# Graph attention over two edge lists, then a gated four-expert feed-forward stage

A Trainium2 kernel in raw Bass, and a series of changes to it. Each change is traced through the code, then its result is given.

The kernel sorts the edges of two graphs, `gnn` and `ffn`, into slots: in `placing` the tensor engine counts one-hot rows into PSUM, the scalar engine copies the running count, the vector engine computes slot numbers and Pool scatters the edges' sources to those slots of `slot_dram`. The walks then gather source rows into a ring, weigh them by exponentials and sum them, in the two `gnn` walks on the tensor engine, and projections run over pairs of 128-node tiles. The expert stage runs `up` and `down` matmuls around a Gelu, stores outputs to `y_dram`, and the vector engine mixes them with gates in `mixed`. Every order between engines is a hand-counted semaphore. `Line` numbers an engine's own instructions, so that a later one can wait for an earlier one on the same engine.

## The inputs

The reference program's inputs, by name, type and shape:

~~~text
x: float32 [6250, 256]
src: int32 [106250]
dst: int32 [106250]
L0_gnn_W1: float32 [256, 256]
L0_gnn_al1: float32 [4, 64]
L0_gnn_ar1: float32 [4, 64]
L0_gnn_b1: float32 [256]
L0_gnn_W2: float32 [256, 256]
L0_gnn_al2: float32 [4, 64]
L0_gnn_ar2: float32 [4, 64]
L0_gnn_b2: float32 [256]
L0_ffn_W_gat: float32 [256, 16]
L0_ffn_att_src: float32 [4, 4]
L0_ffn_att_dst: float32 [4, 4]
L0_ffn_b_gat: float32 [16]
L0_ffn_ln_gamma: float32 [16]
L0_ffn_ln_beta: float32 [16]
L0_ffn_W1: float32 [4, 256, 512]
L0_ffn_b1: float32 [4, 512]
L0_ffn_W2: float32 [4, 512, 256]
L0_ffn_b2: float32 [4, 256]
L0_ffn_edge_index: int32 [2, 131072]
~~~

## The kernel

This version passes the check below. Parts that the changes do not touch are left out, as marked.

~~~python
import concourse.bass as bass
from concourse import mybir
from contextlib import ExitStack
FP = mybir.dt.float32
BF = mybir.dt.bfloat16
I32 = mybir.dt.int32
U32 = mybir.dt.uint32
ALU = mybir.AluOpType
ACT = mybir.ActivationFunctionType
X = mybir.AxisListType.X
P = 128
NODES = 6250
TILES = 50
PAIRS = TILES // 2
SLOTS = TILES * P
DUMMY = SLOTS
HEADS = 4
DIM = 256
CHUNKS = 8
GROUP = CHUNKS * P
E_GNN, E_FFN = 106250, 131072
GROUPS = {"gnn": 104, "ffn": 128}
ROUNDS = 4
STEPS = 4
STEP_COLS = 264
MAX_STEPS = P * STEP_COLS
FILL = 64
BIG_KEY = 8191
NONE = -1.0e30
EPS = 1e-5
EXPERTS, HID = 4, 512
FCH = HID // P
def width(d):
    return HEADS * (d + 1)
class Line:
    def __init__(self, eng, sem, spare):
        self.eng, self.sem, self.spare, self.at, self.k, self.per = eng, sem, spare, 0, None, 0
    def put(self, ins):
        ins.then_inc(self.sem, 1)
        self.at += 1
        return self.at
    def need(self, mark):
        self.eng.wait_ge(self.sem, mark if self.k is None else self.k * self.per + mark)
    def __call__(self, ins):
        self.need(self.put(ins))
    def hold(self, ins):
        self(ins)
        self.eng.sem_inc(self.spare, 1)
    def enter(self, k, per):
        assert self.k is None
        self.k, self.per, self.base = k, per, self.at
    def leave(self, trips):
        assert self.at - self.base == self.per, (self.at, self.base, self.per)
        self.k = None
        self.at = self.base + self.per * trips if trips is not None else None
    def settle(self):
        self.need(self.at)
def build(nc, t, out):
    ctx = ExitStack()
    with ctx:
        def sb(name, shape, dt=FP):
            return ctx.enter_context(nc.sbuf_tensor(name, shape, dt))
        def dram(name, shape, dt=FP):
            return nc.dram_tensor(name, shape, dt, kind="Internal").ap()
        sems = {}
        def S(name):
            if name not in sems:
                sems[name] = ctx.enter_context(nc.semaphore(name))
            return sems[name]
# ... lines 70 to 78 left out
        def bodies(eng, L):
            most = MAX_STEPS // STEPS - 1
            g = layers[L]["g"]
            n = eng.value_load(counts[g][0:1, 0:1], min_val=least_bodies[g], max_val=most)
            if L == "gnn1":
                return 0, n
            if L == "gnn2":
                return n, n
            return eng.value_load(counts["gnn"][0:1, 0:1], min_val=least_bodies["gnn"], max_val=most) * 2, n
        def tile_sem(kind, i):
            return S(f"tile_{kind}{i}")
        def tile_base(name, kind):
            names, each = tile_uses[kind]
            return names.index(name) * each + (16 if kind == "out" else 0)
# ... lines 93 to 98 left out
        def list_base(g, kind):
            return 0 if g == "gnn" else list_adds[kind]
        def hold(eng, sem, value):
            eng.wait_ge(sem, value)
            eng.sem_inc(S("spare_" + eng_name[id(eng)]), 1)
        eng_name = {}
        G = ["gnn", "ffn"]
# ... lines 106 to 148 left out
        ACT_RANKS = {"gnn": 28, "ffn": 34}
        HIST_BODIES = GROUPS["ffn"] // STEPS
        KEY_BODIES = 2
        DVE_RANK_BODIES = TILES - ACT_RANKS["ffn"]
        ACT_RANK_BODIES = ACT_RANKS["ffn"] // 2
# ... lines 154 to 176 left out
        def carve(cols_fp, dt=FP):
            a = at[0]
            at[0] += cols_fp
            v = region[:, a:a + cols_fp]
            return v if dt == FP else v.bitcast(dt)
        MG = max(GROUPS.values()) * CHUNKS
# ... lines 183 to 198 left out
        same = [carve(GROUP // 2, BF).rearrange("p (j c) -> p j c", c=P) for _ in range(2)]
        count_sb = [carve(TILES) for _ in range(CHUNKS)]
        pick = carve(CHUNKS * TILES)
        found = carve(CHUNKS)
        ints = [carve(CHUNKS, I32) for _ in range(5)]
# ... lines 204 to 214 left out
        tb = carve(TILES + 1)
        keyT = carve(P)
        maxdeg = carve(1)
        steps_i = carve(1, I32)
        steps_f = carve(1)
        steps_b = carve(P)
        total_i = carve(1, I32)
        assert at[0] <= 12600, at[0]
        keyB = big2[:, 0:SLOTS]
        rank_parts = sums_f[:, 0:STEPS * TILES].rearrange("p (q t) -> p q t", q=STEPS)
        spread, in_tile = (big2[:, SLOTS + n * TILES * TILES:SLOTS + (n + 1) * TILES * TILES].rearrange("p (n t) -> p n t", t=TILES)
                           for n in range(2))
        w1_sb = region[:, 0:EXPERTS * 2 * HID].rearrange("p (e k f) -> p e k f", e=EXPERTS, k=2)
        w2_sb = region[:, 4096:4096 + EXPERTS * FCH * DIM].rearrange("p (e f n) -> p e f n", e=EXPERTS, f=FCH)
        hT = [region[:, 8192 + e * HID:8192 + (e + 1) * HID].rearrange("p (f n) -> p f n", f=FCH) for e in range(EXPERTS)]
        y_keep = [region[:, 8192 + EXPERTS * HID + h * 2 * DIM:8192 + EXPERTS * HID + (h + 1) * 2 * DIM] for h in range(2)]
        y_back = [region[:, j * EXPERTS * DIM:(j + 1) * EXPERTS * DIM] for j in range(4)]
        yacc, yout = ([prod_all[:, i, r, 0:DIM] for i in range(2)] for r in range(2))
        bank = [ctx.enter_context(nc.psum_tensor(f"bank{b}", [P, 512], FP)) for b in range(8)]
        run_ps = bank[0][:, 0:TILES]
        hist_ps = bank[7][:, 0:TILES]
        layers = {
            "gnn1": dict(g="gnn", d=64, sums=big1, ring=ring, row=row, al=vecs[:, 0, :], ar=vecs[:, 1, :]),
# ... lines 238 to 240 left out
        def tile_cols():
            return er[:, 0:TILES]
        block = ctx.enter_context(nc.Block())
        @block.sync
        def _(sp):
# ... lines 246 to 253 left out
            sp.dma_start(wgat[:, :, :], t["L0_ffn_W_gat"].rearrange("(k p) n -> p k n", p=P)).then_inc(cst, 16)
            sp.dma_start(b2rows[:, :, :], t["L0_ffn_b2"].rearrange("(o e) n -> o e n", o=1)).then_inc(cst, 16)
            with nc.allow_non_contiguous_dma(reason="a bias column per hidden chunk, 8 KB in all"):
                sp.dma_start(b1cols[:, :], t["L0_ffn_b1"].rearrange("e (f p) -> p (e f)", p=P)).then_inc(cst, 16)
# ... lines 258 to 267 left out
            def lows_out(g):
                ng = GROUPS[g]
                sp.wait_ge(S("list_lo_ready"), list_base(g, "lo_ready") + 1)
                sp.dma_start(lo_dram[g].rearrange("(g p j) -> p g j", p=P, j=CHUNKS),
                             lo_b[:, 0:ng * CHUNKS].rearrange("p (g j) -> p g j", j=CHUNKS)).then_inc(S("list_lo_out"), 16)
                sp.wait_ge(S("list_lo_out"), list_base(g, "lo_out") + 16)
            def keys(g):
                sp.wait_ge(S("list_keyT_ready"), list_base(g, "keyT_ready") + 1)
                sp.dma_start(key_dram[g].rearrange("(t p) -> t p", p=P), keyT[0:TILES, :]).then_inc(S("list_key_out"), 16)
                sp.wait_ge(S("list_key_out"), list_base(g, "key_out") + 16)
                sp.dma_start(keyB, key_dram[g].partition_broadcast(P)).then_inc(S("list_keyB_in"), 16)
            def before_placing(g):
                sp.wait_ge(S("list_counts_ready"), list_base(g, "counts_ready") + 1)
                fills = sp.value_load(counts[g][0:1, 1:2], min_val=2, max_val=MAX_STEPS // FILL)
                view = slot_dram[g].rearrange("(k p f) o -> k p (f o)", p=P, f=FILL * ROUNDS)
                with sp.Fori(0, fills) as k:
                    sp.dma_start(view[bass.ds(k, 1), :, :].rearrange("k p f -> (k p) f"), dummy[:, :]).then_inc(S(g + "_filled"), 16)
                lows = lo_dram[g].rearrange("(g n) -> g n", n=GROUP)
                for i in range(2):
                    sp.dma_start(lo_row[i], lows[i:i + 1, :].to_broadcast([P, GROUP])).then_inc(S(f"list_row_in{i}"), 16)
                sp.wait_ge(S("list_order_out"), list_base(g, "order_out") + 16 * TILES)
                with nc.allow_non_contiguous_dma(reason="6400 numbers"):
                    sp.dma_start(order[g][:, 0:TILES], order_dram[g].rearrange("(t p) c -> p (t c)", p=P)).then_inc(S("list_order_in"), 16)
            def placing(g):
                ng = GROUPS[g]
                lows = lo_dram[g].rearrange("(g n) -> g n", n=GROUP)
                with sp.Fori(0, ng // 2 - 1) as k:
                    for i in range(2):
                        hold(sp, S(f"list_row_used{i}"), list_base(g, "row_used") + k + 1)
                        sp.dma_start(lo_row[i], lows[bass.ds(2 * k + (2 + i), 1), :].to_broadcast([P, GROUP])).then_inc(S(f"list_row_in{i}"), 16)
                    for i in range(2):
                        hold(sp, S(f"list_slot_out{i}"), list_base(g, "slot_out") + k * (16 * CHUNKS) + 16 * CHUNKS)
                        sp.sem_inc(S(f"list_slot_free{i}"), 1)
                sp.wait_ge(S("list_step_tiles"), list_base(g, "step_tiles") + 1)
                sp.dma_start(step_dram[g].rearrange("(p f) -> p f", p=P), step_i).then_inc(S("list_steps_out"), 16)
            def walk(L):
                c = layers[L]
                g = c["g"]
                sp.wait_ge(S("list_slots_done"), list_base(g, "slots_done") + 1)
                slots = slot_dram[g].rearrange("(s p r) o -> s p (r o)", p=P, r=2 * ROUNDS)
                tiles = step_dram[g].rearrange("(s c) -> s c", c=2)
                def load_sources(h, s):
                    sp.dma_start(idx[h][:, :], slots[s, :, :].rearrange("s p r -> (s p) r")).then_inc(S(f"walk_idx_in{h}"), 16)
                def load_tiles(h, s):
                    sp.dma_start(tid[h][:, :], tiles[s, :]).then_inc(S(f"walk_tid_in{h}"), 16)
                if L == "gnn2":
                    sp.wait_ge(S("gnn1_walked"), 1)
                for h in range(2):
                    load_sources(h, slice(h, h + 1))
                    load_tiles(h, slice(h, h + 1))
                done, n = bodies(sp, L)
                with sp.Fori(0, n) as k:
                    for h in range(2):
                        for s in (2 * h, 2 * h + 1):
                            hold(sp, S(f"walk_rows_in{s}"), (done + k) * (16 * ROUNDS) + 16 * ROUNDS)
                        load_sources(h, bass.ds(2 * k + (2 + h), 1))
                        hold(sp, S(f"walk_tid_read{h}"), done + k + 1)
                        load_tiles(h, bass.ds(2 * k + (2 + h), 1))
                for h in range(2):
                    hold(sp, S(f"walk_idx_in{h}"), (done + n) * 16 + 16 * (phase_of[L] + 1))
                    hold(sp, S(f"walk_tid_in{h}"), (done + n) * 16 + 16 * (phase_of[L] + 1))
            lists_in("gnn")
            lows_out("gnn")
# ... lines 331 to 335 left out
            walk("gnn1")
            before_placing("ffn")
            walk("gnn2")
            placing("ffn")
            sp.wait_ge(S("list_scattered"), list_base("ffn", "scattered") + 1)
            sp.dma_start(w1_sb, t["L0_ffn_W1"].rearrange("e (k p) f -> p e k f", p=P)).then_inc(S("experts_in"), 16)
            sp.dma_start(w2_sb, t["L0_ffn_W2"].rearrange("e (f p) n -> p e f n", p=P)).then_inc(S("experts_in"), 16)
            walk("ffn")
            sp.wait_ge(S("experts_done"), 1)
            def outputs_in(j, tile):
                sp.dma_start(y_back[j], y_dram[tile, :, :].rearrange("t p n -> (t p) n")).then_inc(S(f"y_in{j}"), 16)
            for j in range(4):
                outputs_in(j, slice(j, j + 1))
            with sp.Fori(0, TILES // 4 - 1) as k:
                for j in range(4):
                    hold(sp, S(f"y_used{j}"), k + 1)
                    outputs_in(j, bass.ds(4 * k + (4 + j), 1))
            for j in range(2):
                sp.wait_ge(S(f"y_used{j}"), TILES // 4)
                outputs_in(j, slice(TILES - 2 + j, TILES - 1 + j))
        @block.gpsimd
        def _(pool):
            eng_name[id(pool)] = "pool"
            line = Line(pool, S("pool_line"), S("spare_pool"))
            line(pool.iota(iota_i[:, :], [[1, P]], base=0, channel_multiplier=0))
            line(pool.iota(part_i[:, :], [[0, 1]], base=0, channel_multiplier=1))
            line(pool.iota(nkey_i[:, :], [[-P, TILES]], base=BIG_KEY, channel_multiplier=-1))
            line(pool.memset(dummy[:, :], DUMMY))
            pool.sem_inc(S("iotas"), 1)
# ... lines 365 to 367 left out
            for i, n in enumerate(["gnn1", "gnn2"]):
                pool.dma_start(table[n][DUMMY:DUMMY + 1, :], dummy_row[:, :]).then_inc(tile_sem("out", i), 16)
            def gather(tile, tab, index, sem):
                pool.indirect_dma_start(tile, None, tab, bass.IndirectOffsetOnAxis(ap=index.bitcast(U32), axis=0)).then_inc(sem, 16)
            def scatter(tab, index, tile, sem, bound=None):
                kw = {} if bound is None else dict(bounds_check=bound, oob_is_err=False)
                pool.indirect_dma_start(tab, bass.IndirectOffsetOnAxis(ap=index.bitcast(U32), axis=0), tile, None, **kw).then_inc(sem, 16)
            def ordering(g):
                pool.wait_ge(S("list_ranked"), list_base(g, "ranked") + 1)
                for n in range(TILES):
                    scatter(order_dram[g], rank_i[:, n:n + 1], node_no[:, n:n + 1], S("list_order_out"))
            def placing(g):
                pool.wait_ge(S("list_counts_ready"), list_base(g, "counts_ready") + 1)
                fills = pool.value_load(counts[g][0:1, 1:2], min_val=2, max_val=MAX_STEPS // FILL)
                hold(pool, S(g + "_filled"), fills * 16)
                with pool.Fori(0, GROUPS[g] // 2) as k:
                    for i in range(2):
                        hold(pool, S(f"list_placed{i}"), list_base(g, "placed") + k + 1)
                        for j in range(CHUNKS):
                            scatter(slot_dram[g], slot_st[i][:, j:j + 1], src_st[i][:, j:j + 1], S(f"list_slot_out{i}"),
                                    MAX_STEPS * ROUNDS * P - 1)
                for i in range(2):
                    pool.wait_ge(S(f"list_slot_out{i}"), list_base(g, "slot_out") + 16 * CHUNKS * GROUPS[g] // 2)
                pool.sem_inc(S("list_scattered"), 1)
                pool.wait_ge(S("list_steps_out"), list_base(g, "steps_out") + 16)
                pool.sem_inc(S("list_slots_done"), 1)
            def walk(L):
                c = layers[L]
                g = c["g"]
                done, n = bodies(pool, L)
                with pool.Fori(0, n) as k:
                    for s in range(STEPS):
                        if s % 2 == 0:
                            hold(pool, S(f"walk_idx_in{s // 2}"), (done + k) * 16 + 16 * (phase_of[L] + 1))
                        hold(pool, S(f"walk_rows_free{s}"), done + k + (phase_of[L] + 1))
                        for r in range(ROUNDS):
                            gather(c["ring"][s][:, r, :], table[L], idx[s // 2][:, (s % 2) * ROUNDS + r:(s % 2) * ROUNDS + r + 1],
                                   S(f"walk_rows_in{s}"))
            def tiles_loop(name, source, target, tiles_out, bound=None, ahead=2):
# ... lines 407 to 429 left out
                for i in range(2):
                    pool.wait_ge(tile_sem("out", i), tile_base(name, "out") + 16 * PAIRS)
            ordering("gnn")
            placing("gnn")
# ... lines 434 to 445 left out
        def _(act):
            eng_name[id(act)] = "act"
            act_line = Line(act, S("act_line"), S("spare_act"))
            def rank_tile(n, keys=slice(0, SLOTS), to=rank):
                return act.activation(junk_act[:, keys], keyB[:, keys], ACT.Sign, bias=neg_key[:, n], accum_out=to[:, n])
            def ranking(g):
# ... lines 452 to 456 left out
            def placing(g):
                with act.Fori(0, GROUPS[g] // 2) as k:
                    for i in range(2):
                        for j in range(CHUNKS):
                            act.wait_ge(S("list_counted"), list_base(g, "counted") + (k * 2 + i) * CHUNKS + (j + 1))
                            act.activation(count_sb[j], run_ps, ACT.Copy).then_inc(S("list_copied"), 1)
            def probabilities(b, s):
                act.wait_ge(S(f"walk_scores{s}"), b + 1)
                act.activation(eprob[s][:, :, :], escore[s][:, :, :], ACT.Exp).then_inc(S(f"walk_probs{s}"), 1)
# ... lines 466 to 494 left out
            def walk(L):
                done, n = bodies(act, L)
                with act.Fori(0, n) as k:
                    for s in range(STEPS):
                        probabilities(done + k, s)
            def roots(name, k):
                for i in range(2):
                    act.wait_ge(tile_sem("var", i), tile_base(name, "var") + (k + 1))
                    act.activation(rstd[i][:, 0:1], mv[i][:, 1:2], ACT.Sqrt, bias=eps_col[:, :]).then_inc(tile_sem("std", i), 1)
            def exponentials(name, k):
                for i in range(2):
                    act.wait_ge(tile_sem("neg", i), tile_base(name, "neg") + (k + 1))
                    act.activation(tmp2[i][:, :], tmp2[i][:, :], ACT.Exp).then_inc(tile_sem("exp", i), 1)
            def copies(name, k):
                for i in range(2):
                    hold(act, tile_sem("T", i), tile_base(name, "T") + (k + 1))
                    act.activation(xnT[i][:, :, :], bank[i][:, 0:DIM].rearrange("p (k n) -> p k n", k=2), ACT.Copy).then_inc(tile_sem("T_copied", i), 1)
                    if name == "projf":
                        act.activation(big2[:, bass.ds(k * 512 + i * DIM, DIM)], bank[i][:, 0:DIM], ACT.Copy).then_inc(S("expert_in_kept"), 1)
            def projection(name, front):
                front(name, 0)
                with act.Fori(0, PAIRS - 1) as k:
                    copies(name, k)
                    front(name, k + 1)
                copies(name, PAIRS - 1)
# ... lines 520 to 531 left out
            act.sem_inc(S("y_kept"), EXPERTS)
            def hidden(k, e):
                act.wait_ge(S("hidden"), k * EXPERTS + (e + 1))
                act.wait_ge(S("expert_out"), k * EXPERTS + (e + 1))
                for f in range(FCH):
                    a = act.activation(hT[e][:, f, :], bank[e][:, f * P:(f + 1) * P], ACT.Gelu,
                                       bias=b1cols[:, e * FCH + f:e * FCH + f + 1])
                a.then_inc(S("gelued"), 1)
            def keep(k, e):
                act.wait_ge(S("expert_out"), k * EXPERTS + (e + 1 + EXPERTS))
                act.activation(y_keep[e // 2][:, (e % 2) * DIM:(e % 2 + 1) * DIM], bank[4 + e][:, 0:DIM], ACT.Copy).then_inc(S("y_kept"), 1)
            def store(k, h):
                act.wait_ge(S("y_kept"), k * EXPERTS + (2 * h + 2 + EXPERTS))
                act.dma_start(y_dram[bass.ds(k, 1), :, 2 * h * DIM:(2 * h + 2) * DIM].rearrange("t p n -> (t p) n"), y_keep[h]).then_inc(S(f"y_out{h}"), 16)
            def late_half(k):
                keep(k, 2)
                keep(k, 3)
                store(k, 1)
            def tile(k, first=False):
                for e in range(EXPERTS):
                    hidden(k, e)
                probabilities(done + k, 0)
                if not first:
                    late_half(k + (-1))
                    hold(act, S("y_out0"), k * 16)
                probabilities(done + k, 1)
                keep(k, 0)
                probabilities(done + k, 2)
                keep(k, 1)
                store(k, 0)
                probabilities(done + k, 3)
                hold(act, S("y_out1"), k * 16) if not first else None
# ... lines 564 to 578 left out
        def _(pe):
            eng_name[id(pe)] = "pe"
            pe.wait_ge(S("consts"), 1)
            def hist_edge(first):
                return pe.matmul(hist_ps, zero_b[:, :], zero_b[:, 0:TILES], start=first, stop=not first, skip_group_check=True)
            def hist_group(g, k, i):
                pe.wait_ge(S(f"list_hot_ready{i}"), list_base(g, "hot_ready") + k * 2 + 2)
                for j in range(CHUNKS):
                    m = pe.matmul(hist_ps, one_lo[i][:, j, :], one_hi[i][:, j, :], start=False, stop=False, skip_group_check=True)
                m.then_inc(S(f"list_hot_used{i}"), 1)
            def keys(g):
                pe.wait_ge(S("list_key_ready"), list_base(g, "key_ready") + 1)
                pe.transpose(bank[5][0:TILES, 0:P], key, ident[:, :]).then_inc(S("list_keyT"), 1)
            def before_placing(g):
                pe.wait_ge(S("list_maxT"), list_base(g, "maxT") + 1)
                pe.transpose(bank[5][0:TILES, 0:P], base, ident[:, :]).then_inc(S("list_maxT_ps"), 1)
                pe.wait_ge(S("list_steps_ready"), list_base(g, "steps_ready") + 1)
                pe.matmul(bank[6][:, 0:TILES + 1], steps_b[0:TILES, :], before[0:TILES, 0:TILES + 1], start=True, stop=True).then_inc(S("list_tb"), 1)
            def placing(g):
                ng = GROUPS[g]
                if g == "ffn":
                    pe.wait_ge(S("fin2_done"), 1)
                pe.wait_ge(S("list_base_ready"), list_base(g, "base_ready") + 1)
                pe.matmul(run_ps, ident[:, :], base, start=True, stop=False, skip_group_check=True).then_inc(S("list_counted"), 1)
                def pairs(k, i):
                    chunk = lo_T[i].rearrange("p (q j) -> p j q", j=CHUNKS)
                    pe.wait_ge(S(f"list_loT{i}"), list_base(g, "loT") + k + 1)
                    for j in range(CHUNKS):
                        m = pe.matmul(bank[3 + 2 * i + j // 4][:, (j % 4) * P:(j % 4 + 1) * P], chunk[:, j, :], chunk[:, j, :],
                                      start=True, stop=True)
                    m.then_inc(S(f"list_same_ps{i}"), 1)
                def count(k, i):
                    chunk = lo_T[i].rearrange("p (q j) -> p j q", j=CHUNKS)
                    pe.wait_ge(S(f"list_hot2_ready{i}"), list_base(g, "hot2_ready") + k * 4 + 4)
                    for j in range(CHUNKS):
                        c = (k * 2 + i) * CHUNKS + (j + 1)
                        pe.wait_ge(S("list_copied"), list_base(g, "copied") + c)
                        pe.matmul(run_ps, one_lo[i][:, j, :], one_hi[i][:, j, :], start=False, stop=False, skip_group_check=True).then_inc(S("list_counted"), 1)
                        look = bank[1 + i][:, j * TILES:(j + 1) * TILES]
                        pe.matmul(look, chunk[:, j, :], count_sb[j], start=True, stop=False, skip_group_check=True)
                        m = pe.matmul(look, same[i][:, j, :], one_hi[i][:, j, :], start=False, stop=True, skip_group_check=True)
                    m.then_inc(S(f"list_looked{i}"), 1)
                pairs(0, 0)
                with pe.Fori(0, ng // 2 - 1) as k:
                    for i in range(2):
                        count(k, i)
                        pairs(k + i, 1 - i)
                last_pair = ng // 2 - 1
                count(last_pair, 0)
                pairs(last_pair, 1)
                count(last_pair, 1)
            def walk(L):
                done, n = bodies(pe, L)
                w = width(64)
                def step(b, s):
                    pe.wait_ge(S(f"walk_rows_free{s}"), b + (phase_of[L] + 2))
                    pe.wait_ge(S("walk_added"), b * STEPS + (s + 1 + 2 * phase_of[L]))
                    for r in range(ROUNDS):
                        m = pe.matmul(bank[s % 2][:, 0:w], ident[:, :], prod[s % 2][:, r, :], start=(r == 0), stop=(r == ROUNDS - 1))
                    m.then_inc(S("walk_summed"), 1)
                if L == "gnn1":
                    hist_edge(True)
                    with pe.Fori(0, HIST_BODIES) as k:
                        for s in range(STEPS):
                            step(k, s)
                            hist_group("ffn", k * 2 + s // 2, s % 2)
                    hist_edge(False).then_inc(S("list_hist_done"), 1)
                    keys("ffn")
                    with pe.Fori(0, n - HIST_BODIES) as k:
                        for s in range(STEPS):
                            step(k + HIST_BODIES, s)
                else:
                    with pe.Fori(0, n) as k:
                        for s in range(STEPS):
                            step(done + k, s)
            def project(name, w, cols):
                def transposes(k):
                    for i in range(2):
                        pe.wait_ge(tile_sem("xn", i), tile_base(name, "xn") + (k + 1))
                        for h in range(2):
                            m = pe.transpose(bank[i][:, h * P:(h + 1) * P], xn[i][:, h * P:(h + 1) * P], ident[:, :])
                        m.then_inc(tile_sem("T", i), 1)
                def products(k):
                    for i in range(2):
                        pe.wait_ge(tile_sem("T_copied", i), tile_base(name, "T_copied") + (k + 1))
                        for h in range(2):
                            m = pe.matmul(bank[2 + i][:, 0:cols], xnT[i][:, h, :], w(h), start=(h == 0), stop=(h == 1))
                        m.then_inc(tile_sem("feat", i), 1)
                transposes(0)
                with pe.Fori(0, PAIRS - 1) as k:
                    products(k)
                    transposes(k + 1)
                    for i in range(2):
                        hold(pe, tile_sem("out_ready", i), tile_base(name, "out_ready") + (k + 1))
                products(PAIRS - 1)
                for i in range(2):
                    pe.wait_ge(tile_sem("out_ready", i), tile_base(name, "out_ready") + PAIRS)
            hist_edge(True)
            with pe.Fori(0, GROUPS["gnn"] // 2) as k:
                for i in range(2):
                    hist_group("gnn", k, i)
            hist_edge(False).then_inc(S("list_hist_done"), 1)
            keys("gnn")
            before_placing("gnn")
            placing("gnn")
            pe.wait_ge(S("constants_loaded"), 16 * 16)
            project("proj1", lambda h: wpair[:, 0, h, :], DIM)
            walk("gnn1")
            before_placing("ffn")
            project("proj2", lambda h: wpair[:, 1, h, :], DIM)
            walk("gnn2")
            placing("ffn")
            project("projf", lambda h: wgat[:, h, :], 16)
            pe.wait_ge(S("experts_in"), 32)
            pe.wait_ge(S("expert_in_kept"), TILES)
            pe.sem_inc(S("expert_out"), EXPERTS)
            def up(k, e):
                pe.wait_ge(S("gelued"), k * EXPERTS + (e + 1))
                for f in range(FCH):
                    for h in range(2):
                        m = pe.matmul(bank[e][:, f * P:(f + 1) * P], w1_sb[:, e, h, f * P:(f + 1) * P],
                                      big2[:, bass.ds(k * DIM + h * P, P)], start=(h == 0), stop=(h == 1))
                m.then_inc(S("hidden"), 1)
            def down(k, e):
                pe.wait_ge(S("gelued"), k * EXPERTS + (e + 1 + EXPERTS))
                pe.wait_ge(S("y_kept"), k * EXPERTS + (e + 1))
                y = bank[4 + e][:, 0:DIM]
                for f in range(FCH):
                    pe.matmul(y, hT[e][:, f, :], w2_sb[:, e, f, :], start=(f == 0), stop=False)
                pe.matmul(y, ones_row[:, :], b2rows[:, e, :], start=False, stop=True).then_inc(S("expert_out"), 1)
            def tile(k, first=False):
                for e in range(EXPERTS):
                    up(k, e)
                if not first:
                    for e in (2, 3):
                        down(k + (-1), e)
                for e in (0, 1):
                    down(k, e)
            tile(0, True)
            with pe.Fori(0, TILES - 1) as k:
                tile(k + 1)
            for e in (2, 3):
                down(TILES - 1, e)
        @block.vector
        def _(dve):
            eng_name[id(dve)] = "dve"
            line = Line(dve, S("dve_line"), S("spare_dve"))
            V = nc.vector
            dve.wait_ge(S("iotas"), 1)
            line(V.tensor_copy(iota_f[:, :], iota_i[:, :]))
            line(V.tensor_copy(iota_b[:, :], iota_i[:, :]))
            line(V.tensor_copy(part_f[:, :], part_i[:, :]))
# ... lines 731 to 734 left out
            line(V.memset(eps_col[:, :], EPS))
            line(V.memset(ones_row[:, :], 1.0))
            for r, w in ((dummy_row, width(64)), (dummy_row_f, width(4))):
                line(V.memset(r[:, 0:w], 0.0))
# ... lines 739 to 767 left out
            def hist_group(g, k, i):
                dve.wait_ge(S(f"list_hot_used{i}"), list_base(g, "hot_used") + k + 1)
                one_hots(g, i, k, one_lo, one_hi, S(f"list_hot_ready{i}"))
            def keys(g):
# ... lines 772 to 779 left out
                dve.sem_inc(S("list_keyT_ready"), 1)
            def rank_tile(n, keys=slice(0, SLOTS), to=rank):
                return V.tensor_scalar(junk[:, keys], keyB[:, keys], key[:, n], None, ALU.is_gt, ALU.add, accum_out=to[:, n])
            def before_placing(g):
# ... lines 784 to 823 left out
            def placing(g):
                ng = GROUPS[g]
                for i in range(2):
                    dve.sem_inc(S(f"list_looked{i}"), 1)
                    dve.sem_inc(S(f"list_slot_free{i}"), 1)
                def first(k, i):
                    dve.wait_ge(S(f"list_looked{i}"), list_base(g, "looked") + k + 1)
                    dve.wait_ge(S(f"list_row_in{i}"), list_base(g, "row_in") + k * 16 + 16)
                    V.tensor_scalar(lo_T[i], lo_row[i], part_f[:, :], None, ALU.is_equal).then_inc(S(f"list_loT{i}"), 1)
                    one_hots(g, i, k, one_lo, one_hi, S(f"list_hot2_ready{i}"))
                    dve.wait_ge(S(f"list_loT{i}"), list_base(g, "loT") + k + 1)
                    dve.sem_inc(S(f"list_row_used{i}"), 1)
                def second(k, i):
                    dve.wait_ge(S(f"list_same_ps{i}"), list_base(g, "same_ps") + k + 1)
                    for h in range(2):
                        V.tensor_tensor(same[i][:, 4 * h:4 * h + 4, :], bank[3 + 2 * i + h][:, :].rearrange("p (j c) -> p j c", c=P),
                                        before[:, :].unsqueeze(1).to_broadcast([P, 4, P]), ALU.mult).then_inc(S(f"list_hot2_ready{i}"), 1)
                def place(k, i):
                    c = bass.ds((2 * k + i) * CHUNKS, CHUNKS)
                    dve.wait_ge(S(f"list_looked{i}"), list_base(g, "looked") + k + 2)
                    line(V.tensor_tensor(pick.rearrange("p (j c) -> p j c", j=CHUNKS), bank[1 + i][:, 0:CHUNKS * TILES].rearrange("p (j c) -> p j c", j=CHUNKS),
                                         one_hi[i], ALU.mult))
                    line(V.tensor_reduce(found, pick.rearrange("p (j c) -> p j c", j=CHUNKS), X, ALU.add))
                    a = line.put(V.tensor_scalar(ints[0], found, float(P), None, ALU.mult))
                    line.need(a)
                    b = line.put(V.tensor_scalar(ints[3], ints[0], 10, None, ALU.arith_shift_right))
                    c1 = line.put(V.tensor_scalar(ints[1], ints[0], 127, 3, ALU.bitwise_and, ALU.logical_shift_left))
                    c2 = line.put(V.tensor_scalar(ints[2], ints[0], 7, 7, ALU.arith_shift_right, ALU.bitwise_and))
                    line.need(b)
                    b = line.put(V.tensor_tensor(ints[4], ints[3], off_f[:, c], ALU.add))
                    line.need(c2)
                    c1 = line.put(V.tensor_tensor(ints[1], ints[1], ints[2], ALU.bitwise_or))
                    line.need(b)
                    b = line.put(V.tensor_scalar(ints[3], ints[4], 10, None, ALU.logical_shift_left))
                    dve.wait_ge(S(f"list_slot_free{i}"), list_base(g, "slot_free") + k + 1)
                    line.put(V.tensor_tensor(src_st[i], src_i[:, c], src_i[:, c], ALU.max))
                    line.need(b)
                    line(V.tensor_tensor(slot_st[i], ints[3], ints[1], ALU.bitwise_or))
                    dve.sem_inc(S(f"list_placed{i}"), 1)
                first(0, 0)
                second(0, 0)
                with dve.Fori(0, ng // 2 - 1) as k:
                    line.enter(k, 2 * 11)
                    for i in range(2):
                        first(k + i, 1 - i)
                        place(k, i)
                        second(k + i, 1 - i)
                    line.leave(ng // 2 - 1)
                last_pair = ng // 2 - 1
                first(last_pair, 1)
                place(last_pair, 0)
                second(last_pair, 1)
                place(last_pair, 1)
                line(V.memset(step_acc, 0.0))
                line(V.tensor_scalar(step_f, iota_f[:, 0:1].to_broadcast([P, STEP_COLS]), 0.0, None, ALU.mult))
                line(V.tensor_scalar(step_f[:, 0:P], iota_f[:, :], 0.0, None, ALU.add))
                line(V.tensor_scalar(step_f[:, P:2 * P], iota_f[:, :], float(P), None, ALU.add))
                line(V.tensor_scalar(step_f[:, 2 * P:STEP_COLS], iota_f[:, 0:STEP_COLS - 2 * P], float(2 * P), None, ALU.add))
                line(V.tensor_scalar(steps_f, part_f[:, :], float(STEP_COLS), None, ALU.mult))
                line(V.tensor_scalar(step_f, step_f, steps_f, None, ALU.add))
                for n_ in range(1, TILES):
                    line(V.scalar_tensor_tensor(step_acc, step_f, tb[:, n_:n_ + 1], step_acc, ALU.is_ge, ALU.add))
                line(V.tensor_copy(step_i, step_acc))
                dve.sem_inc(S("list_step_tiles"), 1)
            def walk(L):
# ... lines 889 to 894 left out
                done, n = bodies(dve, L)
                mine = Line(dve, S(L + "_line"), S("spare_dve"))
                on_pe = L != "ffn"
                if on_pe:
# ... lines 899 to 928 left out
                    def weigh(s):
                        dve.wait_ge(S(f"walk_probs{s}"), done + k + 1)
                        pr = prod[s % 2][:, :, 0:w].rearrange("p r (h d) -> p r h d", h=HEADS)
                        V.tensor_tensor(pr, rg[s][:, :, 0:w].rearrange("p r (h d) -> p r h d", h=HEADS),
                                        eprob[s][:, 0:ROUNDS, :].unsqueeze(3).to_broadcast([P, ROUNDS, HEADS, d + 1]), ALU.mult).then_inc(S(f"walk_rows_free{s}"), 1)
                    def total(s):
                        return sums[:, bass.ds(tiles[s] * w, w)]
                    def rescale(s):
                        tot = total(s).rearrange("p (h d) -> p h d", h=HEADS)
                        return mine.put(V.tensor_tensor(tot, tot, eprob[s][:, ROUNDS, :].unsqueeze(2).to_broadcast([P, HEADS, d + 1]), ALU.mult))
# ... lines 939 to 1004 left out
            def index(name, g, k, i):
                hold(dve, tile_sem("out", i), tile_base(name, "out") + k * 16)
                line.hold(V.tensor_copy(gi[i][:, :], order[g][:, bass.ds(2 * k + i, 1)]))
                dve.sem_inc(tile_sem("index", i), 1)
            def by_turns(parts):
                while parts:
                    parts = [p for p in parts if next(p, StopIteration) is not StopIteration]
            def index_in(name, g, k, i, first=False):
                c = slice(i, i + 1) if first else bass.ds(2 * k + (2 + i), 1)
                V.tensor_copy(gi_in[i][:, :], order[g][:, c]).then_inc(tile_sem("index_in", i), 1)
            def norm(name, g, k, i):
# ... lines 1016 to 1032 left out
                if name == "projf":
                    V.tensor_tensor(big1[:, bass.ds((2 * k + i) * DIM, DIM)], xt[i], xt[i], ALU.max).then_inc(tile_sem("x_free", i), 1)
                else:
                    dve.sem_inc(tile_sem("x_free", i), 1)
# ... lines 1037 to 1065 left out
            def later(turns, part):
                for _ in range(turns):
                    yield True
                yield from part
# ... lines 1070 to 1121 left out
            def first_gather(name, g):
                for i in range(2):
                    index_in(name, g, None, i, True)
            def last_gather(name):
                for i in range(2):
                    dve.wait_ge(tile_sem("x_in", i), tile_base(name, "x_in") + 16 * PAIRS + 16)
            lists("gnn")
            with dve.Fori(0, GROUPS["gnn"] // 2) as k:
# ... lines 1130 to 1164 left out
            for i in range(2):
                dve.wait_ge(tile_sem("out", i), tile_base("fin2", "out") + 16 * PAIRS)
            dve.sem_inc(S("fin2_done"), 1)
            placing("ffn")
# ... lines 1169 to 1188 left out
            def cols(v):
                return v.unsqueeze(2).to_broadcast([P, TILES, 16])
# ... lines 1191 to 1225 left out
            line(V.tensor_tensor(g3, g3, mean.unsqueeze(2).to_broadcast([P, TILES, EXPERTS]), ALU.mult))
            def mixed(k, q, pair, i):
                j = 2 * q + i
                dve.wait_ge(S(f"y_in{j}"), k * 16 + 16)
                for e in range(EXPERTS):
                    gate = gates[:, bass.ds((2 * pair + i) * EXPERTS + e, 1)]
# ... lines 1232 to 1237 left out
                    else:
                        index("mix", "ffn", pair, i)
                        yield
                        V.scalar_tensor_tensor(yout[i], part, gate, prev, ALU.mult, ALU.add).then_inc(tile_sem("out_ready", i), 1)
                dve.wait_ge(tile_sem("out_ready", i), tile_base("mix", "out_ready") + pair + 1)
                dve.sem_inc(S(f"y_used{j}"), 1)
            with dve.Fori(0, TILES // 4) as k:
# ... lines 1245 to 1250 left out
NAMES = ["x", "gnn_src", "gnn_dst", "ffn_src", "ffn_dst", "L0_gnn_W1", "L0_gnn_al1", "L0_gnn_ar1", "L0_gnn_b1",
         "L0_gnn_W2", "L0_gnn_al2", "L0_gnn_ar2", "L0_gnn_b2", "L0_ffn_W_gat", "L0_ffn_att_src", "L0_ffn_att_dst",
         "L0_ffn_b_gat", "L0_ffn_ln_gamma", "L0_ffn_ln_beta", "L0_ffn_W1", "L0_ffn_b1", "L0_ffn_W2", "L0_ffn_b2"]
def kernel(**inputs):
# ... lines 1255 to 1258 left out
    def padded(a, n, fill):
        a = np.asarray(a)
        return np.concatenate([a, np.full((n - a.shape[0],) + a.shape[1:], fill, a.dtype)])
# ... lines 1262 to 1271 left out
    for n in NAMES:
        v = np.ascontiguousarray(a[n])
        arrays[f"in_{n}"] = v
        aps[n] = nc.dram_tensor(f"in_{n}", v.shape, mb.dt.from_np(v.dtype), kind="ExternalInput").ap()
    out = nc.dram_tensor("result", (NODES, DIM), mb.dt.float32, kind="ExternalOutput").ap()
# ... lines 1277 to 1280 left out
~~~

## The check

Each version is built for the chip and then run in the instruction-level simulator with its race detector on. The run must end, and the outputs must be finite and agree with the reference within bounds. A version can fail by a data race (a PSUM bank conflict among them), a semaphore race, a deadlock, NaN or inf, wrong values, a read of memory that it has not written, or a refusal by the build. The simulator fills memory that was never written with NaN and refuses most reads of bytes that still belong to an earlier tile.

## Change 1, to the kernel above

~~~diff
--- before.py
+++ after.py
@@ -600,32 +600,34 @@
                     pe.wait_ge(S("fin2_done"), 1)
                 pe.wait_ge(S("list_base_ready"), list_base(g, "base_ready") + 1)
                 pe.matmul(run_ps, ident[:, :], base, start=True, stop=False, skip_group_check=True).then_inc(S("list_counted"), 1)
-                def pairs(k, i):
-                    chunk = lo_T[i].rearrange("p (q j) -> p j q", j=CHUNKS)
-                    pe.wait_ge(S(f"list_loT{i}"), list_base(g, "loT") + k + 1)
-                    for j in range(CHUNKS):
-                        m = pe.matmul(bank[3 + 2 * i + j // 4][:, (j % 4) * P:(j % 4 + 1) * P], chunk[:, j, :], chunk[:, j, :],
-                                      start=True, stop=True)
-                    m.then_inc(S(f"list_same_ps{i}"), 1)
-                def count(k, i):
-                    chunk = lo_T[i].rearrange("p (q j) -> p j q", j=CHUNKS)
-                    pe.wait_ge(S(f"list_hot2_ready{i}"), list_base(g, "hot2_ready") + k * 4 + 4)
+                def pair(k, i, j):
+                    chunk = lo_T[i].rearrange("p (q j) -> p j q", j=CHUNKS)[:, j, :]
+                    if j == 0:
+                        pe.wait_ge(S(f"list_loT{i}"), list_base(g, "loT") + (k + 1))
+                    m = pe.matmul(bank[3 + 2 * i + j // 4][:, (j % 4) * P:(j % 4 + 1) * P], chunk, chunk, start=True, stop=True)
+                    if j == CHUNKS - 1:
+                        m.then_inc(S(f"list_same_ps{i}"), 1)
+                def count(k, i, following=None):
+                    lows = lo_T[i].rearrange("p (q j) -> p j q", j=CHUNKS)
+                    pe.wait_ge(S(f"list_hot2_ready{i}"), list_base(g, "hot2_ready") + (k * 4 + 4))
                     for j in range(CHUNKS):
                         c = (k * 2 + i) * CHUNKS + (j + 1)
                         pe.wait_ge(S("list_copied"), list_base(g, "copied") + c)
                         pe.matmul(run_ps, one_lo[i][:, j, :], one_hi[i][:, j, :], start=False, stop=False, skip_group_check=True).then_inc(S("list_counted"), 1)
                         look = bank[1 + i][:, j * TILES:(j + 1) * TILES]
-                        pe.matmul(look, chunk[:, j, :], count_sb[j], start=True, stop=False, skip_group_check=True)
+                        pe.matmul(look, lows[:, j, :], count_sb[j], start=True, stop=False, skip_group_check=True)
                         m = pe.matmul(look, same[i][:, j, :], one_hi[i][:, j, :], start=False, stop=True, skip_group_check=True)
-                    m.then_inc(S(f"list_looked{i}"), 1)
-                pairs(0, 0)
+                        if j == CHUNKS - 1:
+                            m.then_inc(S(f"list_looked{i}"), 1)
+                        if following is not None:
+                            pair(*following, j)
+                for j in range(CHUNKS):
+                    pair(0, 0, j)
                 with pe.Fori(0, ng // 2 - 1) as k:
-                    for i in range(2):
-                        count(k, i)
-                        pairs(k + i, 1 - i)
+                    count(k, 0, (k, 1))
+                    count(k, 1, (k + 1, 0))
                 last_pair = ng // 2 - 1
-                count(last_pair, 0)
-                pairs(last_pair, 1)
+                count(last_pair, 0, (last_pair, 1))
                 count(last_pair, 1)
             def walk(L):
                 done, n = bodies(pe, L)
@@ -838,11 +840,13 @@
                     for h in range(2):
                         V.tensor_tensor(same[i][:, 4 * h:4 * h + 4, :], bank[3 + 2 * i + h][:, :].rearrange("p (j c) -> p j c", c=P),
                                         before[:, :].unsqueeze(1).to_broadcast([P, 4, P]), ALU.mult).then_inc(S(f"list_hot2_ready{i}"), 1)
-                def place(k, i):
+                def chosen(k, i):
+                    dve.wait_ge(S(f"list_looked{i}"), list_base(g, "looked") + k + 2)
+                    return line.put(V.tensor_tensor(pick.rearrange("p (j c) -> p j c", j=CHUNKS), bank[1 + i][:, 0:CHUNKS * TILES].rearrange("p (j c) -> p j c", j=CHUNKS),
+                                         one_hi[i], ALU.mult))
+                def place(k, i, picked):
                     c = bass.ds((2 * k + i) * CHUNKS, CHUNKS)
-                    dve.wait_ge(S(f"list_looked{i}"), list_base(g, "looked") + k + 2)
-                    line(V.tensor_tensor(pick.rearrange("p (j c) -> p j c", j=CHUNKS), bank[1 + i][:, 0:CHUNKS * TILES].rearrange("p (j c) -> p j c", j=CHUNKS),
-                                         one_hi[i], ALU.mult))
+                    line.need(picked)
                     line(V.tensor_reduce(found, pick.rearrange("p (j c) -> p j c", j=CHUNKS), X, ALU.add))
                     a = line.put(V.tensor_scalar(ints[0], found, float(P), None, ALU.mult))
                     line.need(a)
@@ -860,20 +864,24 @@
                     line.need(b)
                     line(V.tensor_tensor(slot_st[i], ints[3], ints[1], ALU.bitwise_or))
                     dve.sem_inc(S(f"list_placed{i}"), 1)
-                first(0, 0)
+                def turn(k, i):
+                    second(k + i, 1 - i)
+                    picked = chosen(k, i)
+                    first(k + 1, i)
+                    place(k, i, picked)
+                for i in range(2):
+                    first(0, i)
                 second(0, 0)
                 with dve.Fori(0, ng // 2 - 1) as k:
                     line.enter(k, 2 * 11)
                     for i in range(2):
-                        first(k + i, 1 - i)
-                        place(k, i)
-                        second(k + i, 1 - i)
+                        turn(k, i)
                     line.leave(ng // 2 - 1)
+                line.settle()
                 last_pair = ng // 2 - 1
-                first(last_pair, 1)
-                place(last_pair, 0)
                 second(last_pair, 1)
-                place(last_pair, 1)
+                for i in range(2):
+                    place(last_pair, i, chosen(last_pair, i))
                 line(V.memset(step_acc, 0.0))
                 line(V.tensor_scalar(step_f, iota_f[:, 0:1].to_broadcast([P, STEP_COLS]), 0.0, None, ALU.mult))
                 line(V.tensor_scalar(step_f[:, 0:P], iota_f[:, :], 0.0, None, ALU.add))
~~~

The change interleaves the tensor engine's `pair` matmuls into `count`, and on the vector engine splits `chosen` from `place`, issuing `first(k + 1, i)` between them and waiting for `picked` only inside `place`. Two things are to be checked: whether `chosen` has finished reading `one_hi[i]` before `first` rewrites it, and whether each `pair` finds its `lo_T` filled and its banks already read by `second`.

`chosen(k, i)` issues the multiply that reads `bank[1 + i]` and `one_hi[i]`; `line.put` only attaches an increment to it. `turn` then enters `first(k + 1, i)`. That waits for `list_looked{i}` at k + 2, the value `chosen` already waited for, raised by the tensor engine, and for `list_row_in{i}`, raised by a DMA. It issues the `lo_T[i]` compare and calls `one_hots(g, i, k, one_lo, one_hi, ...)`, which fills `one_hi[i]` for the next group. The wait on the multiply's own increment, `line.need(picked)`, stands in `place`, after that call. Issue order on one queue is not completion, so no semaphore puts the rewrite of `one_hi[i]` after the read.

`pair(k, i, 0)` waits for `list_loT{i}` at k + 1, the increment of the compare in `first(k, i)`. `pair(k, 1)` writes banks 5 and 6 after `count(k - 1, 1)`, and `pair(k + 1, 0)` writes banks 3 and 4 after `count(k, 0)`; each `count` waits for both increments of the matching `second`. That place holds, and the unordered rewrite of `one_hi[i]` is a data race.

Verdict: it fails with a data race.

Result: the version failed with a data race.

~~~text
RaceCondition: Single-core race (core 0)
WRITE(region) without proper synchronization with prior op READ(region) which is DVE instruction #299, but this WRITE is only synchronized with DVE instructions through #296.
Prior Instruction I-3507 : DVE TensorTensor wait:S[list_looked0]>=R[DVE_tmp_3504] out=[dt.float32@region_set+11040:[[12600, 128], [1, 400]]] in=[dt.float32@bank1_set:[[512, 128], [1, 400]], dt.bfloat16@region_set+18432:[[25200, 128], [1, 400]]] op=AluOpType.mult  update:S[dve_line]++1
Current Instruction I-3526 : DVE TensorTensor out=[dt.bfloat16@region_set+18432:[[25200, 128], [1, 400]]] in=[dt.bfloat16@iota_b_set:[[128, 128], [0, 8], [1, 50]], dt.bfloat16@region_set:R[DVE_tmp_3531][[25200, 128], [1, 8], [0, 50]]] op=AluOpType.is_equal  update:S[list_hot2_ready0]++1
~~~

## Change 2, to the kernel above

~~~diff
--- before.py
+++ after.py
@@ -221,6 +221,7 @@
         total_i = carve(1, I32)
         assert at[0] <= 12600, at[0]
         keyB = big2[:, 0:SLOTS]
+        lo_Tb = [big2[:, (1 + i) * GROUP:(1 + i) * GROUP + GROUP // 2].bitcast(BF) for i in range(2)]
         rank_parts = sums_f[:, 0:STEPS * TILES].rearrange("p (q t) -> p q t", q=STEPS)
         spread, in_tile = (big2[:, SLOTS + n * TILES * TILES:SLOTS + (n + 1) * TILES * TILES].rearrange("p (n t) -> p n t", t=TILES)
                            for n in range(2))
@@ -285,7 +286,9 @@
                 lows = lo_dram[g].rearrange("(g n) -> g n", n=GROUP)
                 for i in range(2):
                     sp.dma_start(lo_row[i], lows[i:i + 1, :].to_broadcast([P, GROUP])).then_inc(S(f"list_row_in{i}"), 16)
-                sp.wait_ge(S("list_order_out"), list_base(g, "order_out") + 16 * TILES)
+                sp.wait_ge(S("list_order_out"), list_base(g, "order_out") + 16 * (TILES - 2))
+                for i in range(2):
+                    sp.wait_ge(S(f"list_slot_out{i}"), list_base(g, "slot_out") + 16)
                 with nc.allow_non_contiguous_dma(reason="6400 numbers"):
                     sp.dma_start(order[g][:, 0:TILES], order_dram[g].rearrange("(t p) c -> p (t c)", p=P)).then_inc(S("list_order_in"), 16)
             def placing(g):
~~~

The change adds a view `lo_Tb` of `big2` and, in sync's `before_placing`, replaces the wait for all `list_order_out` increments with one for `TILES - 2` scatters plus a wait on each `list_slot_out{i}`. Two things are to be checked: whether all order scatters have landed in `order_dram[g]` before `order[g]` is loaded, and whether both graphs' first slot scatters can complete without anything sync issues after that wait.

Pool's `ordering` issues `TILES` = 50 scatters into `order_dram[g]`, each adding 16 to the one semaphore `list_order_out`, 800 in all. The new wait passes at 16 * 48 = 768. The scatters are in flight together, and the Trainium skill's page "DMA: Bandwidth & Descriptors" states that an intermediate value does not tell which bytes have landed. The added waits on `list_slot_out{i}` count other DMAs, eight to a semaphore in each trip. Different sets of increments can meet 768, so `order[g]` is loaded behind a semaphore race.

`list_slot_out1` moves only after `place(0, 1)`, which the vector engine issues after `first(1, 0)`. That waits for `list_row_in0` at 32 above its base. `before_placing` loads `lo_row[0]` once, for 16; the next load is in sync's `placing`, which for `ffn` stands after `before_placing("ffn")` and `walk("gnn2")`. Sync would stop there for good. This second fault comes later, because sync executes the `list_order_out` wait first. The diff gives `lo_Tb` no use.

Verdict: it fails with a semaphore race.

Result: the version failed with a semaphore race.

~~~text
SemaphoreRace: SP (I-105) waits for semaphore $114 list_order_out >= 768, which can be met by Pool (I-555) (incremented it to 16), Pool (I-558) (incremented it to 32), Pool (I-561) (incremented it to 48), Pool (I-564) (incremented it to 64), Pool (I-567) (incremented it to 80), Pool (I-570) (incremented it to 96), Pool (I-573) (incremented it to 112), Pool (I-576) (incremented it to 128), Pool (I-579) (incremented it to 144), Pool (I-582) (incremented it to 160), Pool (I-585) (incremented it to 176), Pool (I-588) (incremented it to 192), Pool (I-591) (incremented it to 208), Pool (I-594) (incremented it to 224), Pool (I-597) (incremented it to 240), Pool (I-600) (incremented it to 256), Pool (I-603) (incremented it to 272), Pool (I-606) (incremented it to 288), Pool (I-609) (incremented it to 304), Pool (I-612) (incremented it to 320), Pool (I-615) (incremented it to 336), Pool (I-618) (incremented it to 352), Pool (I-621) (incremented it to 368), Pool (I-624) (incremented it to 384), Pool (I-627) (incremented it to 400), Pool (I-630) (incremented it to 416), Pool (I-633) (incremented it to 432), Pool (I-636) (incremented it to 448), Pool (I-639) (incremented it to 464), Pool (I-642) (incremented it to 480), Pool (I-645) (incremented it to 496), Pool (I-648) (incremented it to 51 [cut]
~~~

## Change 3, to the kernel above

~~~diff
--- before.py
+++ after.py
@@ -600,32 +600,34 @@
                     pe.wait_ge(S("fin2_done"), 1)
                 pe.wait_ge(S("list_base_ready"), list_base(g, "base_ready") + 1)
                 pe.matmul(run_ps, ident[:, :], base, start=True, stop=False, skip_group_check=True).then_inc(S("list_counted"), 1)
-                def pairs(k, i):
-                    chunk = lo_T[i].rearrange("p (q j) -> p j q", j=CHUNKS)
-                    pe.wait_ge(S(f"list_loT{i}"), list_base(g, "loT") + k + 1)
-                    for j in range(CHUNKS):
-                        m = pe.matmul(bank[3 + 2 * i + j // 4][:, (j % 4) * P:(j % 4 + 1) * P], chunk[:, j, :], chunk[:, j, :],
-                                      start=True, stop=True)
-                    m.then_inc(S(f"list_same_ps{i}"), 1)
-                def count(k, i):
-                    chunk = lo_T[i].rearrange("p (q j) -> p j q", j=CHUNKS)
-                    pe.wait_ge(S(f"list_hot2_ready{i}"), list_base(g, "hot2_ready") + k * 4 + 4)
+                def pair(k, i, j):
+                    chunk = lo_T[i].rearrange("p (q j) -> p j q", j=CHUNKS)[:, j, :]
+                    if j == 0:
+                        pe.wait_ge(S(f"list_loT{i}"), list_base(g, "loT") + (k + 1))
+                    m = pe.matmul(bank[3 + 2 * i + j // 4][:, (j % 4) * P:(j % 4 + 1) * P], chunk, chunk, start=True, stop=True)
+                    if j == CHUNKS - 1:
+                        m.then_inc(S(f"list_same_ps{i}"), 1)
+                def count(k, i, following=None):
+                    lows = lo_T[i].rearrange("p (q j) -> p j q", j=CHUNKS)
+                    pe.wait_ge(S(f"list_hot2_ready{i}"), list_base(g, "hot2_ready") + (k * 4 + 4))
                     for j in range(CHUNKS):
                         c = (k * 2 + i) * CHUNKS + (j + 1)
                         pe.wait_ge(S("list_copied"), list_base(g, "copied") + c)
                         pe.matmul(run_ps, one_lo[i][:, j, :], one_hi[i][:, j, :], start=False, stop=False, skip_group_check=True).then_inc(S("list_counted"), 1)
                         look = bank[1 + i][:, j * TILES:(j + 1) * TILES]
-                        pe.matmul(look, chunk[:, j, :], count_sb[j], start=True, stop=False, skip_group_check=True)
+                        pe.matmul(look, lows[:, j, :], count_sb[j], start=True, stop=False, skip_group_check=True)
                         m = pe.matmul(look, same[i][:, j, :], one_hi[i][:, j, :], start=False, stop=True, skip_group_check=True)
-                    m.then_inc(S(f"list_looked{i}"), 1)
-                pairs(0, 0)
+                        if j == CHUNKS - 1:
+                            m.then_inc(S(f"list_looked{i}"), 1)
+                        if following is not None:
+                            pair(*following, j)
+                for j in range(CHUNKS):
+                    pair(0, 0, j)
                 with pe.Fori(0, ng // 2 - 1) as k:
-                    for i in range(2):
-                        count(k, i)
-                        pairs(k + i, 1 - i)
+                    count(k, 0, (k, 1))
+                    count(k, 1, (k + 1, 0))
                 last_pair = ng // 2 - 1
-                count(last_pair, 0)
-                pairs(last_pair, 1)
+                count(last_pair, 0, (last_pair, 1))
                 count(last_pair, 1)
             def walk(L):
                 done, n = bodies(pe, L)
@@ -838,11 +840,12 @@
                     for h in range(2):
                         V.tensor_tensor(same[i][:, 4 * h:4 * h + 4, :], bank[3 + 2 * i + h][:, :].rearrange("p (j c) -> p j c", c=P),
                                         before[:, :].unsqueeze(1).to_broadcast([P, 4, P]), ALU.mult).then_inc(S(f"list_hot2_ready{i}"), 1)
+                def chosen(k, i):
+                    dve.wait_ge(S(f"list_looked{i}"), list_base(g, "looked") + k + 2)
+                    return line.put(V.tensor_tensor(pick.rearrange("p (j c) -> p j c", j=CHUNKS), bank[1 + i][:, 0:CHUNKS * TILES].rearrange("p (j c) -> p j c", j=CHUNKS),
+                                         one_hi[i], ALU.mult))
                 def place(k, i):
                     c = bass.ds((2 * k + i) * CHUNKS, CHUNKS)
-                    dve.wait_ge(S(f"list_looked{i}"), list_base(g, "looked") + k + 2)
-                    line(V.tensor_tensor(pick.rearrange("p (j c) -> p j c", j=CHUNKS), bank[1 + i][:, 0:CHUNKS * TILES].rearrange("p (j c) -> p j c", j=CHUNKS),
-                                         one_hi[i], ALU.mult))
                     line(V.tensor_reduce(found, pick.rearrange("p (j c) -> p j c", j=CHUNKS), X, ALU.add))
                     a = line.put(V.tensor_scalar(ints[0], found, float(P), None, ALU.mult))
                     line.need(a)
@@ -860,20 +863,27 @@
                     line.need(b)
                     line(V.tensor_tensor(slot_st[i], ints[3], ints[1], ALU.bitwise_or))
                     dve.sem_inc(S(f"list_placed{i}"), 1)
-                first(0, 0)
+                def turn(k, i):
+                    second(k + i, 1 - i)
+                    picked = chosen(k, i)
+                    line.need(picked)
+                    dve.sem_inc(S("spare_dve"), 1)
+                    first(k + 1, i)
+                    place(k, i)
+                for i in range(2):
+                    first(0, i)
                 second(0, 0)
                 with dve.Fori(0, ng // 2 - 1) as k:
                     line.enter(k, 2 * 11)
                     for i in range(2):
-                        first(k + i, 1 - i)
-                        place(k, i)
-                        second(k + i, 1 - i)
+                        turn(k, i)
                     line.leave(ng // 2 - 1)
+                line.settle()
                 last_pair = ng // 2 - 1
-                first(last_pair, 1)
-                place(last_pair, 0)
                 second(last_pair, 1)
-                place(last_pair, 1)
+                for i in range(2):
+                    line.need(chosen(last_pair, i))
+                    place(last_pair, i)
                 line(V.memset(step_acc, 0.0))
                 line(V.tensor_scalar(step_f, iota_f[:, 0:1].to_broadcast([P, STEP_COLS]), 0.0, None, ALU.mult))
                 line(V.tensor_scalar(step_f[:, 0:P], iota_f[:, :], 0.0, None, ALU.add))
~~~

The change interleaves the `pair` matmuls into `count`, and on the vector engine moves `first(k + 1, i)` between `chosen` and `place`, with a wait for `chosen` before `first`. Two things are to be checked: whether `chosen` has finished reading `one_hi[i]` and `bank[1 + i]` before either is rewritten, and whether the new order lets every `list_row_in`, `list_loT`, `list_same_ps` and `list_looked` wait be met.

`line.need(picked)` waits for `self.k * self.per + mark`, every numbered instruction up to the multiply; each turn numbers 11, the 22 given to `line.enter`. Only then does `first(k + 1, i)` refill `one_hi[i]`. The tensor engine rewrites `bank[1 + i]` in `count(k + 1, i)`, whose wait at 4k + 8 needs the one-hots issued after that wait. Both reads are over in time.

`first(k + 1, i)` needs its row, which sync loads once `list_row_used{i}` is k + 1, before looking at that trip's slots. It rewrites `lo_T[i]` and the one-hots after `list_looked{i}` reaches k + 2; matmuls complete in program order (the Trainium skill, "TensorE: Matmul & The Clock Gate"), so `pair(k, i)` and `count(k, i)` are done with them.

`count(k, 0)` needs `first(k, 0)` and `second(k, 0)`, both issued earlier, and carries `pair(k, 1)`, whose `first(k, 1)` is also issued earlier, releasing `second(k, 1)` and `chosen(k, 0)`. `first(k + 1, 0)` then feeds `pair(k + 1, 0)` inside `count(k, 1)`, releasing `second(k + 1, 0)` and `chosen(k, 1)`. The tail closes the last pair, so every wait is met.

Verdict: it passes the check.

Result: the version passed the check.

## Change 4, to the kernel above

~~~diff
--- before.py
+++ after.py
@@ -691,34 +691,27 @@
             project("projf", lambda h: wgat[:, h, :], 16)
             pe.wait_ge(S("experts_in"), 32)
             pe.wait_ge(S("expert_in_kept"), TILES)
-            pe.sem_inc(S("expert_out"), EXPERTS)
-            def up(k, e):
-                pe.wait_ge(S("gelued"), k * EXPERTS + (e + 1))
-                for f in range(FCH):
-                    for h in range(2):
-                        m = pe.matmul(bank[e][:, f * P:(f + 1) * P], w1_sb[:, e, h, f * P:(f + 1) * P],
-                                      big2[:, bass.ds(k * DIM + h * P, P)], start=(h == 0), stop=(h == 1))
-                m.then_inc(S("hidden"), 1)
-            def down(k, e):
-                pe.wait_ge(S("gelued"), k * EXPERTS + (e + 1 + EXPERTS))
-                pe.wait_ge(S("y_kept"), k * EXPERTS + (e + 1))
-                y = bank[4 + e][:, 0:DIM]
-                for f in range(FCH):
-                    pe.matmul(y, hT[e][:, f, :], w2_sb[:, e, f, :], start=(f == 0), stop=False)
-                pe.matmul(y, ones_row[:, :], b2rows[:, e, :], start=False, stop=True).then_inc(S("expert_out"), 1)
-            def tile(k, first=False):
+            pe.sem_inc(S("expert_out"), 2)
+            with pe.Fori(0, TILES) as k:
+                def up(e):
+                    pe.wait_ge(S("gelued"), k * EXPERTS + (e + 1))
+                    for f in range(FCH):
+                        for h in range(2):
+                            m = pe.matmul(bank[e % 2][:, f * P:(f + 1) * P], w1_sb[:, e, h, f * P:(f + 1) * P],
+                                          big2[:, bass.ds(k * DIM + h * P, P)], start=(h == 0), stop=(h == 1))
+                    m.then_inc(S("hidden"), 1)
+                def down(e):
+                    pe.wait_ge(S("gelued"), k * EXPERTS + (e + 3))
+                    pe.wait_ge(S("y_kept"), k * EXPERTS + (e + 1))
+                    y = bank[2 + e % 2][:, 0:DIM]
+                    for f in range(FCH):
+                        pe.matmul(y, hT[e % 2][:, f, :], w2_sb[:, e, f, :], start=(f == 0), stop=False)
+                    pe.matmul(y, ones_row[:, :], b2rows[:, e, :], start=False, stop=True).then_inc(S("expert_out"), 1)
+                up(0)
                 for e in range(EXPERTS):
-                    up(k, e)
-                if not first:
-                    for e in (2, 3):
-                        down(k + (-1), e)
-                for e in (0, 1):
-                    down(k, e)
-            tile(0, True)
-            with pe.Fori(0, TILES - 1) as k:
-                tile(k + 1)
-            for e in (2, 3):
-                down(TILES - 1, e)
+                    if e + 1 < EXPERTS:
+                        up(e + 1)
+                    down(e)
         @block.vector
         def _(dve):
             eng_name[id(dve)] = "dve"
~~~

The change rewrites the tensor engine's expert loop to alternate two hidden banks, two `hT` buffers and two output banks, running each `up` one expert ahead of `down`. Two things are to be checked: whether the banks and `hT` buffers used by `up` and `down` are those that `hidden` and `keep` use, and whether the `expert_out`, `gelued` and `y_kept` thresholds match the increments both engines make.

`up(e)` now writes `bank[e % 2]`, and `down(e)` reads `hT[e % 2]` and writes `bank[2 + e % 2]`. The scalar engine's code is unchanged: `hidden(k, e)` reads `bank[e]` and writes `hT[e]`, and `keep` reads `bank[4 + e]`. Only experts 0 and 1 agree on the hidden bank and `hT`, and banks 4 to 7 receive no output. That is a fault in the values.

The old `down(TILES - 1, 3)` waits for `gelued` at 204 where 50 tiles give 200, so `gelued` starts at 4, as `y_kept` does by `act.sem_inc(S("y_kept"), EXPERTS)`. In trip 0 the new `down(0)` waits for `gelued` at 3 and `y_kept` at 1, both true before any Gelu has run. After `up(0)` and `up(1)` it reads `hT[0]`.

`hidden(0, 0)` is released by `hidden` at 1, from `up(0)`, and `expert_out` at 1, covered by the opening 2. Its Gelu writes `hT[0]`, and neither wait covers the `down(0)` read. This is expert 0 of the first tile, before any `keep`, so the data race is met first.

Verdict: it fails with a data race.

Result: the version failed with a data race.

~~~text
RaceCondition: Single-core race (core 0)
WRITE(region) without proper synchronization with prior op READ(region) which is PE instruction #11765, but this WRITE is only synchronized with PE instructions through #11756.
Prior Instruction I-3116 :  PE Matmult wait:S[y_kept]>=R[PE_tmp_3078] out=[dt.float32@bank2_set:[[512, 128], [1, 256]]] in=[dt.float32@region_set+4096:[[12600, 128], [1, 256]], dt.float32@region_set+8192:[[12600, 128], [1, 128]]] start_tensor_calc=True stop_tensor_calc=False tile_size=(128, 128) tile_position=(0, 0) 
Current Instruction I-2073 : ACT Activation wait:S[expert_out]>=1 out=[dt.float32@region_set+8192:[[12600, 128], [1, 128]]] in=[dt.float32@bank0_set:[[512, 128], [1, 128]], dt.float32@b1cols_set:[[16, 128], [1, 1]], 1, 0] func=ActivationFunctionType.Gelu 
~~~
